# A change to a kernel

A Trainium2 kernel in raw Bass. Each change is traced through the code before it is run; then its result is given, and at the end why.

## The inputs

The reference program's inputs, by name, type and shape:

~~~text
x: float32 [64, 64, 256]
ctx_2048: float32 [64, 64, 256]
L0_xattn_q_w: float32 [256, 2048]
L0_xattn_q_b: float32 [2048]
L0_xattn_k_w: float32 [256, 2048]
L0_xattn_k_b: float32 [2048]
L0_xattn_v_w: float32 [256, 2048]
L0_xattn_v_b: float32 [2048]
L0_xattn_ki_w: float32 [256, 2048]
L0_xattn_ki_b: float32 [2048]
L0_xattn_vi_w: float32 [256, 2048]
L0_xattn_vi_b: float32 [2048]
L0_xattn_o_w: float32 [2048, 256]
L0_xattn_o_b: float32 [256]
L0_xattn_nq_s: float32 [2048]
L0_xattn_nkt_s: float32 [2048]
L0_xattn_nki_s: float32 [2048]
L0_ffn_ln_w: float32 [256]
L0_ffn_ln_b: float32 [256]
L0_ffn_W1: float32 [1024, 256]
L0_ffn_b1: float32 [1024]
L0_ffn_W2: float32 [256, 1024]
L0_ffn_b2: float32 [256]
~~~

## The kernel

This version passes the check below. Parts that the changes do not touch are left out, as marked.

~~~python
from contextlib import ExitStack
import concourse.bass as bass
from concourse import mybir
F32 = mybir.dt.float32
F16 = mybir.dt.float16
BF16 = mybir.dt.bfloat16
I32 = mybir.dt.int32
ALU = mybir.AluOpType
ACT = mybir.ActivationFunctionType
AX_X = mybir.AxisListType.X
P = 128
SEQ = 64
DIM = 256
KC = DIM // P
HEADS = 16
HEAD = 128
INNER = HEADS * HEAD
FF = 4 * DIM
FC = FF // P
TILE = 512
BLOCKS = TILE // P
QUAD = 4
GROUP = 32
EXPONENT = 0x7F800000
ROUNDER = 1.5 * 2.0**23 / 64
LARGEST = 127.0 / 64
LN_EPS = 1e-5
RMS_EPS = 1e-6
RING = 16
class Item:
    def __init__(self, value, first=None, last=None):
        self.value = value
        self.first = value if first is None else first
        self.last = self.first if last is None else last
    def __add__(self, k):
        return Item(self.value + k, self.first + k, self.last + k)
    def exists(self, total):
        inside = 0 <= self.first < total
        assert inside == (0 <= self.last < total), "a loop's turns have the same pieces of work"
        return inside
def passes(high_a, low_a, high_b, low_b):
    return ((high_a, high_b), (high_a, low_b), (low_a, high_b))
def build(nc, x, ctx_in, q_w, q_b, ki_w, ki_b, vi_w, vi_b, o_w, o_b, nq_s, nki_s,
# ... lines 44 to 54 left out
    with ExitStack() as keep:
        def sb(name, shape, dt, stack=keep):
            return stack.enter_context(nc.sbuf_tensor(name, shape, dt))
        def sem(name, stack=keep):
            return stack.enter_context(nc.semaphore(name))
# ... lines 60 to 65 left out
        gram_h = sb("gram_h", [P, 2, KC, DIM], F16)
        gram_l = sb("gram_l", [P, 2, KC, DIM], F16)
        gram_row = sb("gram_row", [P, 2 * DIM], F32)
        gram_const = sb("gram_const", [P, 2], F32)
        vecs = sb("vecs", [P, 5 * HEADS], F32)
        out_bias = sb("out_bias", [P, DIM], F32)
# ... lines 72 to 75 left out
        ident = sb("ident", [P, P], F32)
# ... lines 77 to 82 left out
        bank = [keep.enter_context(nc.psum_tensor(f"bank{i}", [P, 512], F32)) for i in range(8)]
        setup(nc, locals())
        main(nc, locals())
def quantise_constants(eng, sem, base, amax, expo, add, top):
    eng.wait_ge(sem, base)
    eng.tensor_scalar(expo.bitcast(I32), amax.bitcast(I32), EXPONENT, None, ALU.bitwise_and).then_inc(sem, 1)
    eng.wait_ge(sem, base + 1)
    eng.tensor_scalar(add, expo, ROUNDER, None, ALU.mult).then_inc(sem, 1)
    eng.tensor_scalar(top, expo, LARGEST, None, ALU.mult).then_inc(sem, 1)
def grouped(ap):
    return ap.rearrange("p (g e) -> p g e", e=GROUP)
def per_group(ap):
    return ap.unsqueeze(2).to_broadcast([P, ap.shape[1], GROUP])
def setup(nc, k):
    bank = k["bank"]
    ident, ident_b, vecs = k["ident"], k["ident_b"], k["vecs"]
    with ExitStack() as ctx:
        def sb(name, shape, dt):
            return ctx.enter_context(nc.sbuf_tensor(name, shape, dt))
        def sem(name):
            return ctx.enter_context(nc.semaphore(name))
        names = ["k", "q", "v", "o"]
        raw = {n: sb(f"raw_{n}", [P, KC * INNER], F32) for n in names}
        highs = {"k": k["wk_h"], "q": k["wq_h"], "v": k["wv_h"], "o": k["wo_h"]}
        lows = {"k": k["wk_l"], "q": k["wq_l"], "v": k["wv_l"], "o": k["wo_l"]}
        w1_raw = sb("w1_raw", [P, FC * DIM], F32)
        w2_raw = sb("w2_raw", [P, KC * FF], F32)
        amax = sb("amax", [P, 2, FC * DIM // GROUP], F32)
        expo = sb("expo", [P, 2, FC * DIM // GROUP], F32)
        add = sb("add", [P, 2, FC * DIM // GROUP], F32)
        top = sb("top", [P, 2, FC * DIM // GROUP], F32)
        nq_row = sb("nq_row", [P, INNER], F32)
        nk_row = sb("nk_row", [P, INNER], F32)
        vec_rows = sb("vec_rows", [5 * HEADS, HEAD], F32)
        wT = sb("wT", [P, HEADS, DIM], F32)
        ob_row = sb("ob_row", [P, DIM], F32)
        w_q = wT[:].rearrange("p h n -> p (h n)").bitcast(BF16)
        w1_q, w2_q = w_q[:, 0:FC * DIM], w_q[:, FC * DIM:2 * FC * DIM]
        loaded = {n: sem(f"loaded_{n}") for n in names}
        w1_loaded, w2_loaded = sem("w1_loaded"), sem("w2_loaded")
        vec_loaded, rows_loaded, norms_loaded = sem("vec_loaded"), sem("rows_loaded"), sem("norms_loaded")
        masks, ones_set = sem("masks"), sem("ones_set")
        vecs_mm, vecs_ready = sem("vecs_mm"), sem("vecs_ready")
        turned, turned_out = sem("turned"), sem("turned_out")
        gram_mm, gram_hi, gram_lo = sem("gram_mm"), sem("gram_hi"), sem("gram_lo")
        row_mm, row_out = sem("row_mm"), sem("row_out")
        obias_mm, obias_out = sem("obias_mm"), sem("obias_out")
        split_hi, split_lo = sem("split_hi"), sem("split_lo")
        scaled = sem("scaled")
        quant = sem("quant")
        ff_turned, ff_out = sem("ff_turned"), sem("ff_out")
        sources = {"k": "ki_w", "q": "q_w", "v": "vi_w", "o": "o_w"}
        n_turns = HEADS // 2
        QSTEPS = 7
        with nc.Block() as block:
            @block.sync
            def _(sp):
                for i, name in enumerate(("q_b", "ki_b", "nq_s", "nki_s", "vi_b")):
                    sp.dma_start(vec_rows[i * HEADS:(i + 1) * HEADS, :],
                                 k[name].rearrange("(h d) -> h d", d=HEAD)).then_inc(vec_loaded, 16)
                for n in names:
                    width = INNER if n != "o" else DIM
                    sp.dma_start(raw[n][:].rearrange("p (c n) -> p c n", n=width),
                                 k[sources[n]].rearrange("(c p) n -> p c n", p=P)).then_inc(loaded[n], 16)
            @block.scalar
            def _(act):
                for row, name in ((nq_row, "nq_s"), (nk_row, "nki_s")):
                    act.dma_start(row[:], k[name].unsqueeze(0).to_broadcast([P, INNER])).then_inc(norms_loaded, 16)
                act.dma_start(w1_raw[:].rearrange("p (a n) -> p a n", n=DIM),
                              k["W1"].rearrange("(a p) n -> p a n", p=P)).then_inc(w1_loaded, 16)
                act.dma_start(w2_raw[:].rearrange("p (a n) -> p a n", n=FF),
                              k["W2"].rearrange("(a p) n -> p a n", p=P)).then_inc(w2_loaded, 16)
                for row, name in ((ob_row, "o_b"), (k["b1_row"], "b1"), (k["b2_row"], "b2"),
                                  (k["lnw_row"], "ln_w"), (k["lnb_row"], "ln_b")):
                    act.dma_start(row[:], k[name].unsqueeze(0).to_broadcast([P, row.shape[1]])).then_inc(rows_loaded, 16)
                def split(n, i):
                    act.activation(highs[n][:], raw[n][:], ACT.Identity).then_inc(split_hi, 1)
                def turned_evacuation(g):
                    for t in range(1, n_turns, 2):
                        act.wait_ge(turned, g * n_turns + t + 1)
                        act.activation(wT[:, 2 * t:2 * t + 2, :].rearrange("p h n -> p (h n)"),
                                       bank[t % 2][:], ACT.Identity).then_inc(turned_out, 1)
                def gram_high(g):
                    act.wait_ge(gram_mm, g + 1)
                    for c in range(KC):
                        act.activation(k["gram_h"][:, g, c, :], bank[2 + c][:, 0:DIM],
                                       ACT.Identity).then_inc(gram_hi, 1)
                turned_evacuation(0)
                act.wait_ge(gram_mm, 1)
                for c in range(KC):
                    act.activation(k["gram_h"][:, 1, c, :], bank[2 + c][:, 0:DIM], ACT.Identity).then_inc(gram_hi, 1)
                turned_evacuation(1)
                act.wait_ge(loaded["q"], 16)
                split("q", 0)
                act.wait_ge(gram_mm, 2)
                for c in range(KC):
                    act.activation(k["gram_h"][:, 0, c, :], bank[2 + c][:, 0:DIM], ACT.Identity).then_inc(gram_hi, 1)
                act.wait_ge(loaded["v"], 16)
                split("v", 1)
                act.wait_ge(loaded["o"], 16)
                split("o", 2)
                act.wait_ge(scaled, 3)
                split("k", 3)
                for t in range(4):
                    act.wait_ge(ff_turned, t + 1)
                    src = bank[t % 2][:].bitcast(BF16)
                    dst = k["w1T"][:, t, :] if t < 2 else k["w2T"][:, 4 * (t - 2):4 * (t - 1), :].rearrange("p k n -> p (k n)")
                    act.activation(dst, src, ACT.Identity).then_inc(ff_out, 1)
            @block.gpsimd
            def _(pool):
                for t in (k["minus_half"], ident, k["same_batch"]):
                    pool.memset(t[:], -0.5 if t is k["minus_half"] else 0.0).then_inc(ones_set, 1)
                pool.memset(k["spread"][:], 0.0).then_inc(ones_set, 1)
                pool.memset(k["diag_of"][:], 0.0).then_inc(ones_set, 1)
                pool.wait_ge(ones_set, 5)
                pool.affine_select(out=ident[:], in_=ident[:], compare_op=ALU.not_equal, fill=1.0, base=0,
                                   pattern=[[-1, P]], channel_multiplier=1).then_inc(masks, 1)
                pool.wait_ge(masks, 1)
                pool.tensor_copy(ident_b[:], ident[:]).then_inc(masks, 1)
                pool.tensor_copy(k["ident_h"][:], ident[:]).then_inc(masks, 1)
                for b in range(2):
                    rows = slice(b * SEQ, (b + 1) * SEQ)
                    pool.wait_ge(masks, 3 + 4 * b)
                    pool.memset(k["same_batch"][rows, rows], 1.0).then_inc(masks, 1)
                    pool.tensor_copy(k["diag_of"][rows, :], ident[rows, rows]).then_inc(masks, 1)
                    pool.tensor_copy(k["spread"][rows, b, 0:SEQ], ident[rows, rows]).then_inc(masks, 1)
                    pool.tensor_copy(k["spread"][rows, b, SEQ:P], ident[rows, rows]).then_inc(masks, 1)
                pool.wait_ge(masks, 11)
                for i, n in enumerate(("q", "v", "o", "k")):
                    pool.wait_ge(split_hi, i + 1)
                    pool.tensor_tensor(lows[n][:], raw[n][:], highs[n][:], ALU.subtract).then_inc(split_lo, 1)
                pool.wait_ge(split_lo, 4)
            @block.vector
            def _(dve):
                dve.wait_ge(vecs_mm, 1)
                dve.tensor_copy(vecs[:], bank[7][:, 0:5 * HEADS]).then_inc(vecs_ready, 1)
                def turned_evacuation(g):
                    for t in range(0, n_turns, 2):
                        dve.wait_ge(turned, g * n_turns + t + 1)
                        dve.tensor_copy(wT[:, 2 * t:2 * t + 2, :].rearrange("p h n -> p (h n)"),
                                        bank[t % 2][:]).then_inc(row_out, 1)
                def gram_low(order, g):
                    dve.wait_ge(gram_hi, KC * (order + 1))
                    for c in range(KC):
                        dve.tensor_tensor(k["gram_l"][:, g, c, :], bank[2 + c][:, 0:DIM], k["gram_h"][:, g, c, :],
                                          ALU.subtract).then_inc(gram_lo, 1)
                    dve.wait_ge(row_mm, order + 1)
                    dve.tensor_scalar(k["gram_row"][:, g * DIM:(g + 1) * DIM], bank[4][:, 0:DIM], 2.0, None, ALU.mult)
                    dve.tensor_scalar(k["gram_const"][:, g:g + 1], bank[5][:, 0:1], 1.0 / INNER, RMS_EPS,
                                      ALU.mult, ALU.add).then_inc(gram_lo, 1)
                turned_evacuation(0)
                dve.wait_ge(norms_loaded, 32)
                dve.tensor_tensor(nq_row[:], nq_row[:], nk_row[:], ALU.mult).then_inc(scaled, 1)
                gram_low(0, 1)
                turned_evacuation(1)
                dve.wait_ge(scaled, 1)
                dve.wait_ge(loaded["k"], 16)
                dve.wait_ge(turned, n_turns)
                for c in range(KC):
                    part = raw["k"][:, c * INNER:(c + 1) * INNER]
                    dve.tensor_tensor(part, part, nq_row[:], ALU.mult).then_inc(scaled, 1)
                gram_low(1, 0)
                hs = lambda i: vecs[:, i * HEADS:(i + 1) * HEADS]
                dve.tensor_tensor(hs(2), hs(2), hs(3), ALU.mult).then_inc(vecs_ready, 1)
                dve.wait_ge(vecs_ready, 2)
                dve.tensor_tensor(hs(1), hs(1), hs(2), ALU.mult).then_inc(vecs_ready, 1)
                dve.wait_ge(obias_mm, 1)
                dve.wait_ge(rows_loaded, 80)
                dve.tensor_tensor(k["out_bias"][:], bank[6][:, 0:DIM], ob_row[:], ALU.add).then_inc(obias_out, 1)
                for i, (w, wq, arrived) in enumerate(((w1_raw, w1_q, w1_loaded), (w2_raw, w2_q, w2_loaded))):
                    base = QSTEPS * i
                    dve.wait_ge(arrived, 16)
                    dve.tensor_reduce(amax[:, i, :], grouped(w[:]), AX_X, ALU.max,
                                      apply_absolute_value=True).then_inc(quant, 1)
                    quantise_constants(dve, quant, base + 1, amax[:, i, :], expo[:, i, :], add[:, i, :], top[:, i, :])
                    dve.wait_ge(quant, base + 4)
                    dve.tensor_tensor(grouped(w[:]), grouped(w[:]), per_group(add[:, i, :]), ALU.add).then_inc(quant, 1)
                    dve.wait_ge(quant, base + 5)
                    dve.tensor_tensor(grouped(w[:]), grouped(w[:]), per_group(add[:, i, :]), ALU.subtract).then_inc(quant, 1)
                    dve.wait_ge(quant, base + 6)
                    dve.tensor_tensor(grouped(wq), grouped(w[:]), per_group(top[:, i, :]), ALU.min).then_inc(quant, 1)
            @block.tensor
            def _(pe):
                pe.wait_ge(masks, 11)
                pe.wait_ge(vec_loaded, 80)
                pe.transpose(bank[7][:, 0:5 * HEADS], vec_rows[:], ident[0:5 * HEADS, 0:5 * HEADS]).then_inc(vecs_mm, 1)
                pe.wait_ge(vecs_ready, 1)
                for order, (n, vec) in enumerate((("k", 1), ("q", 0))):
                    pe.wait_ge(loaded[n], 16)
                    for t in range(n_turns):
                        done = order * (n_turns // 2) + t // 2
                        if done >= 1:
                            pe.wait_ge(row_out if t % 2 == 0 else turned_out, done)
                        for h in range(2):
                            for c in range(KC):
                                mm = pe.transpose(bank[t % 2][:, (2 * h + c) * P:(2 * h + c + 1) * P],
                                                  raw[n][:, c * INNER + (2 * t + h) * HEAD:c * INNER + (2 * t + h + 1) * HEAD],
                                                  ident[:])
                        mm.then_inc(turned, 1)
                    pe.wait_ge(row_out, (order + 1) * n_turns // 2)
                    pe.wait_ge(turned_out, (order + 1) * n_turns // 2)
                    if order == 1:
                        pe.wait_ge(gram_lo, KC + 1)
                    for c in range(KC):
                        for h in range(HEADS):
                            mm = pe.matmul(bank[2 + c][:, 0:DIM], wT[:, h, c * P:(c + 1) * P], wT[:, h, :],
                                           start=h == 0, stop=h == HEADS - 1)
                    mm.then_inc(gram_mm, 1)
                    for h in range(HEADS):
                        col = vecs[:, vec * HEADS + h:vec * HEADS + h + 1]
                        pe.matmul(bank[4][:, 0:DIM], col.to_broadcast([P, P]), wT[:, h, :],
                                  start=h == 0, stop=h == HEADS - 1)
                    for h in range(HEADS):
                        col = vecs[:, vec * HEADS + h:vec * HEADS + h + 1]
                        mm = pe.matmul(bank[5][:, 0:1], col.to_broadcast([P, P]), col,
                                       start=h == 0, stop=h == HEADS - 1)
                    mm.then_inc(row_mm, 1)
                    if order == 0:
                        pe.wait_ge(gram_hi, KC)
                pe.wait_ge(loaded["o"], 16)
                for h in range(HEADS):
                    mm = pe.matmul(bank[6][:, 0:DIM], vecs[:, 4 * HEADS + h:4 * HEADS + h + 1].to_broadcast([P, P]),
                                   raw["o"][:, h * DIM:(h + 1) * DIM], start=h == 0, stop=h == HEADS - 1)
                mm.then_inc(obias_mm, 1)
                for t in range(4):
                    if t >= 2:
                        pe.wait_ge(ff_out, t - 1)
                    pe.wait_ge(quant, QSTEPS * (t // 2 + 1))
                    dst = bank[t % 2][:].bitcast(BF16)
                    for i in range(8):
                        if t < 2:
                            src = w1_q[:, i * DIM + t * P:i * DIM + (t + 1) * P]
                        else:
                            kk, a = 4 * (t - 2) + i // 2, i % 2
                            src = w2_q[:, a * FF + kk * P:a * FF + (kk + 1) * P]
                        mm = pe.transpose(dst[:, i * P:(i + 1) * P], src, ident_b[:])
                    mm.then_inc(ff_turned, 1)
def main(nc, k):
    (wq_h, wq_l, wk_h, wk_l, wv_h, wv_l, wo_h, wo_l) = (k[n] for n in (
        "wq_h", "wq_l", "wk_h", "wk_l", "wv_h", "wv_l", "wo_h", "wo_l"))
    w1T, w2T, gram_h, gram_l, gram_row, gram_const = (k[n] for n in (
        "w1T", "w2T", "gram_h", "gram_l", "gram_row", "gram_const"))
    vecs, out_bias, b1_row, b2_row, lnw_row, lnb_row = (k[n] for n in (
        "vecs", "out_bias", "b1_row", "b2_row", "lnw_row", "lnb_row"))
    ident, ident_b, ident_h, same_batch, spread, diag_of, minus_half = (k[n] for n in (
        "ident", "ident_b", "ident_h", "same_batch", "spread", "diag_of", "minus_half"))
# ... lines 329 to 331 left out
    with ExitStack() as ctx:
        def sb(name, shape, dt):
            return ctx.enter_context(nc.sbuf_tensor(name, shape, dt))
        def sem(name):
            return ctx.enter_context(nc.semaphore(name))
        def product_bank(j, product):
            return k["bank"][(j + "qvkao".index(product)) % 4]
# ... lines 339 to 397 left out
        def at_tile(turn, per, k):
            return Item(turn.value * per + k, turn.first * per + k, turn.last * per + k)
        def block_of(turn, u, ahead):
            u += ahead
            return at_tile(turn, BLOCKS, u), turn + u // BLOCKS, u % BLOCKS
        def ring(turn, u):
            return x_ring[:, bass.ds((turn.value % (RING // BLOCKS)) * (BLOCKS * DIM) + u * DIM, DIM)]
        def tile_chunk(buf, chunk):
            return buf[:, :, chunk, :]
        def need(eng, semaphore, item, total, per=1, step=None):
            if item.exists(total):
                eng.wait_ge(semaphore, item.value * per + (per if step is None else step))
        def half_count(b, u):
            return b.value * 8 + (16 - 8 * u)
        def prob_halves(parity_, i):
            rows = slice(i * SEQ, (i + 1) * SEQ)
            src = bank_t[rows, :].bitcast(F16).rearrange("p (m q) -> p m q", q=SEQ)
            return p_T[rows, parity_, :, :, :, i, :].rearrange("p s h b q -> p (s h b) q"), src
        def xb_block(u):
            return xb[:, u * DIM:(u + 1) * DIM]
        def move(eng, copy, dst, src, turn, chunk0, done):
            if turn.exists(n_tiles):
                need(eng, xc_lo, at_tile(turn, BLOCKS, BLOCKS - 1), n_blocks)
                copy(dst[:, :, chunk0:chunk0 + KC, :], src[:, :, chunk0:chunk0 + KC, :]).then_inc(done, 1)
        def turns(eng, body):
            for lo, hi in ((0, 1), (1, 2), (2, 3), (3, n_tiles - 2), (n_tiles - 2, n_tiles - 1), (n_tiles - 1, n_tiles)):
                if hi - lo == 1:
                    body(Item(lo))
                else:
                    with eng.Fori(lo, hi) as i:
                        body(Item(i, lo, hi - 1))
            for t in range(n_tiles, n_tiles + 2):
                body(Item(t))
        with nc.Block() as block:
            @block.sync
            def _(sp):
                def load(b, turn, u):
                    if not b.exists(n_blocks):
                        return
                    need(sp, gy_step, b + -2, n_blocks, GY_STEPS, 3)
                    need(sp, y_done, b + -RING, n_blocks)
                    rows = bass.ds(b.value * P, P)
                    sp.dma_start(ring(turn, u), x_rows[rows, :]).then_inc(x_in[u % 2], 16)
                    sp.dma_start(c_in[:, u % 2, :], c_rows[rows, :]).then_inc(c_arr[u % 2], 16)
                for b in range(6):
                    load(*block_of(Item(0), 0, b))
                def body(turn):
                    for u in range(BLOCKS):
                        load(*block_of(turn, u, 6))
                        b, _, v = block_of(turn, u, -8)
                        if b.exists(n_blocks):
                            need(sp, y_done, b, n_blocks)
                            sp.dma_start(out_rows[bass.ds(b.value * P, P), :], y_out[:, v % 2, :]).then_inc(stored[v % 2], 16)
                turns(sp, body)
                for u in range(2):
                    sp.wait_ge(stored[u], 16 * (n_blocks // 2))
            @block.tensor
            def _(pe):
                def project(dst, w_h, w_l, j, chunk0):
                    for c in range(KC):
                        cols = slice(c * INNER + j * HEAD, c * INNER + (j + 1) * HEAD)
                        for i, (w, t) in enumerate(passes(w_h, w_l, xc_h, xc_l)):
                            mm = pe.matmul(dst[:], w[:, cols], tile_chunk(t, chunk0 + c),
                                           start=c == 0 and i == 0, stop=c == KC - 1 and i == 2)
                    return mm
                def q_project(turn, n, j):
                    if n.exists(n_heads):
                        need(pe, v_lo, n + -1, n_heads)
                        if j == 0:
                            need(pe, x_moved, turn, n_tiles, 2)
                        project(product_bank(j, "q"), wq_h, wq_l, j, 0).then_inc(q_mm, 1)
                def k_project(n, j):
                    if n.exists(n_heads):
                        need(pe, av_lo, n + -5, n_heads)
                        project(product_bank(j, "k"), wk_h, wk_l, j, KC).then_inc(k_mm, 1)
# ... lines 473 to 533 left out
                def turn_inputs(b, u):
                    if not b.exists(n_blocks):
                        return
                    need(pe, xn_done, b, n_blocks)
                    pe.wait_ge(c_arr[u % 2], half_count(b, u % 2))
                    need(pe, fs_done, b + -1, n_blocks)
                    for i, src in enumerate((xn, xn, c_in, c_in)):
                        mm = pe.transpose(bank_prep[:, i * P:(i + 1) * P], src[:, u % 2, (i % 2) * P:(i % 2 + 1) * P], ident[:])
                    mm.then_inc(xc_mm, 1)
# ... lines 543 to 552 left out
                def key_factors(b):
                    if b.exists(n_blocks):
                        need(pe, diag_done, b, n_blocks)
                        pe.matmul(bank_prep[:, 0:SEQ], same_batch[:], rk_diag[:], start=True, stop=True).then_inc(fb_mm, 1)
                def spread_factors(b):
                    if b.exists(n_blocks):
                        need(pe, fb_done, b, n_blocks)
                        for i in range(2):
                            mm = pe.matmul(bank_prep[:, i * SEQ:(i + 1) * SEQ], spread[:, i, :], f_block[:],
                                           start=True, stop=True)
                        mm.then_inc(fs_mm, 1)
# ... lines 564 to 590 left out
                def ff_down(b):
                    if b.exists(n_blocks):
                        need(pe, gT_done, b, n_blocks)
                        for c in range(FC):
                            mm = pe.matmul(bank_ff[:, 0:DIM], g_T[:, c * P:(c + 1) * P], w2T[:, c, :],
                                           start=c == 0, stop=c == FC - 1)
                        mm.then_inc(fl2_mm, 1)
# ... lines 598 to 637 left out
                def turned_out(j, i):
                    dst, src = prob_halves(((j - 3) // 2) % 2, i)
                    act.activation(dst, src, ACT.Identity).then_inc(p_out, 1)
# ... lines 641 to 692 left out
                def inputs_high(turn, b, u):
                    if b.exists(n_blocks):
                        need(act, xc_mm, b, n_blocks)
                        need(act, c_moved, turn, n_tiles, 2)
                        act.activation(next_h[:, u, :, :].rearrange("p s t -> p (s t)"), bank_prep[:],
                                       ACT.Identity).then_inc(xc_hi, 1)
# ... lines 699 to 706 left out
                def by_batch(ap):
                    return ap[:].rearrange("p (b t) -> p b t", t=SEQ)
                def over_keys(ap):
                    return ap[:].unsqueeze(2).to_broadcast([P, 8, SEQ])
                def inverse_root(dst, src, cols):
                    return pool.tensor_tensor(dst, src, minus_half[:, 0:cols], ALU.pow)
                def ln_power(b):
                    if b.exists(n_blocks):
                        need(pool, ln_step, b, n_blocks, LN_STEPS)
                        inverse_root(ln_rstd[:], ln_mv[:, 1:2], 1).then_inc(ln_pow, 1)
                def rms_power(b):
                    if b.exists(n_blocks):
                        need(pool, gy_step, b, n_blocks, GY_STEPS)
                        inverse_root(rms[:], ms[:], 2).then_inc(rms_pow, 1)
                def norm_rows(dst, centred, src, mv, rstd, b, step):
                    pool.tensor_tensor(centred, src, mv[:, 0:1].to_broadcast([P, DIM]), ALU.subtract).then_inc(step, 1)
                    need(pool, step, b, n_blocks)
                    return pool.tensor_tensor(dst, centred, rstd[:].to_broadcast([P, DIM]), ALU.mult)
                def block_norm(b, block_turn, u):
                    if b.exists(n_blocks):
                        need(pool, ln_pow, b, n_blocks)
                        need(pool, gy_step, b + -2, n_blocks, GY_STEPS, 3)
                        norm_rows(xn[:, u % 2, :], xn[:, u % 2, :], ring(block_turn, u), ln_mv, ln_rstd, b, xn_step).then_inc(xn_done, 1)
                        need(pool, xn_done, b, n_blocks)
                        x_b = ring(block_turn, u)
                        pool.tensor_tensor(x_b, x_b, out_bias[:], ALU.add).then_inc(xres, 1)
                def inner_norm(b, u):
                    need(pool, fa2_pow, b, n_blocks)
                    norm_rows(ln_out[:], ln_out[:], xb_block(u), g_mv, g_rstd, b, in_step).then_inc(h_step, 1)
                    need(pool, h_step, b, n_blocks, 2, 1)
                    pool.tensor_tensor(ln_out[:], ln_out[:], lnw_row[:], ALU.mult).then_inc(h_step, 1)
                    need(pool, h_step, b, n_blocks, 2)
                    pool.tensor_tensor(h_in[:], ln_out[:], lnb_row[:], ALU.add).then_inc(h_done, 1)
                def round_groups(tmp, src, add, b, step):
                    pool.tensor_tensor(grouped(tmp[:]), grouped(src[:]), per_group(add[:]), ALU.add).then_inc(step, 1)
                    need(pool, step, b, n_blocks, 2, 1)
                    pool.tensor_tensor(grouped(tmp[:]), grouped(tmp[:]), per_group(add[:]), ALU.subtract).then_inc(step, 1)
# ... lines 744 to 808 left out
                def low(dst, src, high, done):
                    dve.tensor_tensor(dst, src, high, ALU.subtract).then_inc(done, 1)
# ... lines 811 to 819 left out
                def inputs_low(b, u):
                    if b.exists(n_blocks):
                        need(dve, xc_hi, b, n_blocks)
                        low(next_l[:, u, :, :].rearrange("p s t -> p (s t)"), bank_prep[:],
                            next_h[:, u, :, :].rearrange("p s t -> p (s t)"), xc_lo)
# ... lines 825 to 839 left out
                def key_diagonal(b):
                    if b.exists(n_blocks):
                        need(dve, rms_pow, b, n_blocks)
                        dve.tensor_scalar(rk_diag[:], diag_of[:], rms[:, 1:2], None, ALU.mult).then_inc(diag_done, 1)
                def factor_block(b):
                    if b.exists(n_blocks):
                        need(dve, fb_mm, b, n_blocks)
                        dve.tensor_scalar(f_block[:], bank_prep[:, 0:SEQ], rms[:, 0:1], float(HEAD) ** -0.5,
                                          ALU.mult, ALU.mult).then_inc(fb_done, 1)
                def factor_store(b, block_turn, u):
                    if b.exists(n_blocks):
                        need(dve, fs_mm, b, n_blocks)
                        at = (block_turn.value % 2) * TILE + u * P
                        dve.tensor_copy(factors[:, bass.ds(at, P)], bank_prep[:, 0:P]).then_inc(fs_done, 1)
# ... lines 854 to 873 left out
                def ff_group_constants(b):
                    if b.exists(n_blocks):
                        need(dve, h_done, b, n_blocks)
                        need(dve, fq_done, b + -1, n_blocks)
                        dve.tensor_reduce(h_amax[:], grouped(h_in[:]), AX_X, ALU.max,
                                          apply_absolute_value=True).then_inc(fq_step, 1)
                        quantise_constants(dve, fq_step, b.value * FQ_STEPS + 1, h_amax[:], h_expo[:], h_add[:], h_top[:])
                def ff_up_out(b, half):
                    if b.exists(n_blocks):
                        need(dve, fl1_mm, b, n_blocks, 2, half + 1)
                        need(dve, gelu_done, b + -1, n_blocks)
                        cols = slice(half * 512, (half + 1) * 512)
                        dve.tensor_tensor(up[:, cols], bank_ff[:], b1_row[:, cols], ALU.add).then_inc(up_done, 1)
                def ff_mid_constants(b):
                    if b.exists(n_blocks):
                        need(dve, gelu_done, b, n_blocks)
                        need(dve, gq_done, b + -1, n_blocks)
                        dve.tensor_reduce(g_amax[:], grouped(act_out[:]), AX_X, ALU.max,
                                          apply_absolute_value=True).then_inc(gq_step, 1)
                        quantise_constants(dve, gq_step, b.value * GQ_STEPS + 1, g_amax[:], g_expo[:], g_add[:], g_top[:])
                def ff_quantised(b, rounded, tmp, top, dst, done):
                    if b.exists(n_blocks):
                        need(dve, rounded, b, n_blocks, 2)
                        dve.tensor_tensor(grouped(dst[:]), grouped(tmp[:]), per_group(top[:]), ALU.min).then_inc(done, 1)
                def ff_out(b, block_turn, u):
                    if not b.exists(n_blocks):
                        return
                    need(dve, fl2_mm, b, n_blocks)
                    dve.tensor_tensor(down[:], bank_ff[:, 0:DIM], b2_row[:], ALU.add).then_inc(out_step, 1)
                    need(dve, out_step, b, n_blocks, OUT_STEPS, 1)
                    need(dve, y_done, b + -1, n_blocks)
                    dve.tensor_tensor(res[:], down[:], xb_block(u), ALU.add).then_inc(out_step, 1)
                def by_batch(ap):
                    return ap[:].rearrange("p (b t) -> p b t", t=SEQ)
# ... lines 908 to 991 left out
_INS = ['x', 'ctx_2048', 'L0_xattn_q_w', 'L0_xattn_q_b', 'L0_xattn_ki_w', 'L0_xattn_ki_b', 'L0_xattn_vi_w',
        'L0_xattn_vi_b', 'L0_xattn_o_w', 'L0_xattn_o_b', 'L0_xattn_nq_s', 'L0_xattn_nki_s', 'L0_ffn_ln_w',
        'L0_ffn_ln_b', 'L0_ffn_W1', 'L0_ffn_b1', 'L0_ffn_W2', 'L0_ffn_b2']
def kernel(**inputs):
# ... lines 996 to 1002 left out
    for name in _INS:
        a = _np.ascontiguousarray(inputs[name])
        arrays[f"in_{name}_dram"] = a
        args.append(nc.dram_tensor(f"in_{name}_dram", a.shape, _mybir.dt.from_np(a.dtype), kind="ExternalInput").ap())
    y = nc.dram_tensor("out_0_dram", inputs["x"].shape, F32, kind="ExternalOutput").ap()
# ... lines 1008 to 1011 left out
~~~

## The check

Each version is built for the chip and then run in the instruction-level simulator with its race detector on. The run must end, and the outputs must be finite and agree with the reference within bounds. A version can fail by a data race, a semaphore race, a deadlock, NaN or inf, wrong values, a read of memory that it has not written, or a refusal by the build. The simulator fills memory that was never written with NaN and refuses most reads of bytes that still belong to an earlier tile.

## Change 1, to the kernel above

~~~diff
--- before.py
+++ after.py
@@ -107,26 +107,31 @@
         lows = {"k": k["wk_l"], "q": k["wq_l"], "v": k["wv_l"], "o": k["wo_l"]}
         w1_raw = sb("w1_raw", [P, FC * DIM], F32)
         w2_raw = sb("w2_raw", [P, KC * FF], F32)
-        amax = sb("amax", [P, 2, FC * DIM // GROUP], F32)
-        expo = sb("expo", [P, 2, FC * DIM // GROUP], F32)
-        add = sb("add", [P, 2, FC * DIM // GROUP], F32)
-        top = sb("top", [P, 2, FC * DIM // GROUP], F32)
+        amax, expo, add, top = (sb(n, [P, FC * DIM // GROUP], F32) for n in ("amax", "expo", "add", "top"))
         nq_row = sb("nq_row", [P, INNER], F32)
         nk_row = sb("nk_row", [P, INNER], F32)
         vec_rows = sb("vec_rows", [5 * HEADS, HEAD], F32)
-        wT = sb("wT", [P, HEADS, DIM], F32)
+        wT = sb("wT", [P, HEADS, DIM + 1], F32)
         ob_row = sb("ob_row", [P, DIM], F32)
-        w_q = wT[:].rearrange("p h n -> p (h n)").bitcast(BF16)
+        corner = sb("corner", [P, P], F32)
+        cols = sb("cols", [P, KC], F32)
+        diag = sb("diag", [P, DIM], F32)
+        squares = sb("squares", [P, 2 * HEADS], F32)
+        square_sum = sb("square_sum", [P, 2], F32)
+        ones = sb("ones", [P, P], F32)
+        w_q = nk_row[:].bitcast(BF16)
         w1_q, w2_q = w_q[:, 0:FC * DIM], w_q[:, FC * DIM:2 * FC * DIM]
         loaded = {n: sem(f"loaded_{n}") for n in names}
         w1_loaded, w2_loaded = sem("w1_loaded"), sem("w2_loaded")
         vec_loaded, rows_loaded, norms_loaded = sem("vec_loaded"), sem("rows_loaded"), sem("norms_loaded")
         masks, ones_set = sem("masks"), sem("ones_set")
-        vecs_mm, vecs_ready = sem("vecs_mm"), sem("vecs_ready")
-        turned, turned_out = sem("turned"), sem("turned_out")
-        gram_mm, gram_hi, gram_lo = sem("gram_mm"), sem("gram_hi"), sem("gram_lo")
-        row_mm, row_out = sem("row_mm"), sem("row_out")
-        obias_mm, obias_out = sem("obias_mm"), sem("obias_out")
+        vecs_mm, vecs_ready, bias_column = sem("vecs_mm"), sem("vecs_ready"), sem("bias_column")
+        squared = sem("squared")
+        turned, turned_even, turned_odd = sem("turned"), sem("turned_even"), sem("turned_odd")
+        gram_mm, corner_out, corner_mm = sem("gram_mm"), sem("corner_out"), sem("corner_mm")
+        gram_hi, gram_lo = sem("gram_hi"), sem("gram_lo")
+        const_mm, obias_mm, obias_out = sem("const_mm"), sem("obias_mm"), sem("obias_out")
+        column_out, diag_out, row_mm, row_out = sem("column_out"), sem("diag_out"), sem("row_mm"), sem("row_out")
         split_hi, split_lo = sem("split_hi"), sem("split_lo")
         scaled = sem("scaled")
         quant = sem("quant")
@@ -134,55 +139,58 @@
         sources = {"k": "ki_w", "q": "q_w", "v": "vi_w", "o": "o_w"}
         n_turns = HEADS // 2
         QSTEPS = 7
+        GRAMS = (("k", 1), ("q", 0))
+        gram_banks = ((bank[2], bank[3]), (bank[4], bank[5]))
+        row_banks = (bank[6], bank[6], bank[7])
+        row_at = (0, DIM, DIM)
         with nc.Block() as block:
             @block.sync
             def _(sp):
-                for i, name in enumerate(("q_b", "ki_b", "nq_s", "nki_s", "vi_b")):
-                    sp.dma_start(vec_rows[i * HEADS:(i + 1) * HEADS, :],
-                                 k[name].rearrange("(h d) -> h d", d=HEAD)).then_inc(vec_loaded, 16)
-                for n in names:
+                def load(n):
                     width = INNER if n != "o" else DIM
                     sp.dma_start(raw[n][:].rearrange("p (c n) -> p c n", n=width),
                                  k[sources[n]].rearrange("(c p) n -> p c n", p=P)).then_inc(loaded[n], 16)
+                load("k")
+                sp.dma_start(w1_raw[:].rearrange("p (a n) -> p a n", n=DIM),
+                             k["W1"].rearrange("(a p) n -> p a n", p=P)).then_inc(w1_loaded, 16)
+                load("q")
+                load("v")
+                sp.dma_start(w2_raw[:].rearrange("p (a n) -> p a n", n=FF),
+                             k["W2"].rearrange("(a p) n -> p a n", p=P)).then_inc(w2_loaded, 16)
+                load("o")
             @block.scalar
             def _(act):
+                for i, name in enumerate(("q_b", "ki_b", "nq_s", "nki_s", "vi_b")):
+                    act.dma_start(vec_rows[i * HEADS:(i + 1) * HEADS, :],
+                                  k[name].rearrange("(h d) -> h d", d=HEAD)).then_inc(vec_loaded, 16)
                 for row, name in ((nq_row, "nq_s"), (nk_row, "nki_s")):
                     act.dma_start(row[:], k[name].unsqueeze(0).to_broadcast([P, INNER])).then_inc(norms_loaded, 16)
-                act.dma_start(w1_raw[:].rearrange("p (a n) -> p a n", n=DIM),
-                              k["W1"].rearrange("(a p) n -> p a n", p=P)).then_inc(w1_loaded, 16)
-                act.dma_start(w2_raw[:].rearrange("p (a n) -> p a n", n=FF),
-                              k["W2"].rearrange("(a p) n -> p a n", p=P)).then_inc(w2_loaded, 16)
                 for row, name in ((ob_row, "o_b"), (k["b1_row"], "b1"), (k["b2_row"], "b2"),
                                   (k["lnw_row"], "ln_w"), (k["lnb_row"], "ln_b")):
                     act.dma_start(row[:], k[name].unsqueeze(0).to_broadcast([P, row.shape[1]])).then_inc(rows_loaded, 16)
-                def split(n, i):
+                def high_parts(n):
                     act.activation(highs[n][:], raw[n][:], ACT.Identity).then_inc(split_hi, 1)
-                def turned_evacuation(g):
+                def turned_evacuation(order):
                     for t in range(1, n_turns, 2):
-                        act.wait_ge(turned, g * n_turns + t + 1)
-                        act.activation(wT[:, 2 * t:2 * t + 2, :].rearrange("p h n -> p (h n)"),
-                                       bank[t % 2][:], ACT.Identity).then_inc(turned_out, 1)
-                def gram_high(g):
-                    act.wait_ge(gram_mm, g + 1)
+                        act.wait_ge(turned, order * n_turns + t + 1)
+                        act.activation(wT[:, 2 * t:2 * t + 2, 0:DIM], bank[t % 2][:].rearrange("p (h n) -> p h n", h=2),
+                                       ACT.Identity).then_inc(turned_odd, 1)
+                def gram_high(order, g):
+                    act.wait_ge(corner_mm, order + 1)
                     for c in range(KC):
-                        act.activation(k["gram_h"][:, g, c, :], bank[2 + c][:, 0:DIM],
+                        act.activation(k["gram_h"][:, g, c, :], gram_banks[order][c][:, 0:DIM],
                                        ACT.Identity).then_inc(gram_hi, 1)
                 turned_evacuation(0)
-                act.wait_ge(gram_mm, 1)
-                for c in range(KC):
-                    act.activation(k["gram_h"][:, 1, c, :], bank[2 + c][:, 0:DIM], ACT.Identity).then_inc(gram_hi, 1)
+                for n in ("q", "v"):
+                    act.wait_ge(loaded[n], 16)
+                    high_parts(n)
+                gram_high(0, 1)
                 turned_evacuation(1)
-                act.wait_ge(loaded["q"], 16)
-                split("q", 0)
-                act.wait_ge(gram_mm, 2)
-                for c in range(KC):
-                    act.activation(k["gram_h"][:, 0, c, :], bank[2 + c][:, 0:DIM], ACT.Identity).then_inc(gram_hi, 1)
-                act.wait_ge(loaded["v"], 16)
-                split("v", 1)
                 act.wait_ge(loaded["o"], 16)
-                split("o", 2)
+                high_parts("o")
                 act.wait_ge(scaled, 3)
-                split("k", 3)
+                high_parts("k")
+                gram_high(1, 0)
                 for t in range(4):
                     act.wait_ge(ff_turned, t + 1)
                     src = bank[t % 2][:].bitcast(BF16)
@@ -194,7 +202,8 @@
                     pool.memset(t[:], -0.5 if t is k["minus_half"] else 0.0).then_inc(ones_set, 1)
                 pool.memset(k["spread"][:], 0.0).then_inc(ones_set, 1)
                 pool.memset(k["diag_of"][:], 0.0).then_inc(ones_set, 1)
-                pool.wait_ge(ones_set, 5)
+                pool.memset(ones[:], 1.0).then_inc(ones_set, 1)
+                pool.wait_ge(ones_set, 6)
                 pool.affine_select(out=ident[:], in_=ident[:], compare_op=ALU.not_equal, fill=1.0, base=0,
                                    pattern=[[-1, P]], channel_multiplier=1).then_inc(masks, 1)
                 pool.wait_ge(masks, 1)
@@ -216,94 +225,115 @@
             def _(dve):
                 dve.wait_ge(vecs_mm, 1)
                 dve.tensor_copy(vecs[:], bank[7][:, 0:5 * HEADS]).then_inc(vecs_ready, 1)
-                def turned_evacuation(g):
+                dve.wait_ge(vecs_ready, 1)
+                dve.tensor_tensor(squares[:], vecs[:, 0:2 * HEADS], vecs[:, 0:2 * HEADS], ALU.mult).then_inc(squared, 1)
+                dve.wait_ge(squared, 1)
+                dve.tensor_reduce(square_sum[:], squares[:].rearrange("p (g h) -> p g h", g=2), AX_X, ALU.add).then_inc(squared, 1)
+                dve.tensor_copy(wT[:, :, DIM], vecs[:, HEADS:2 * HEADS]).then_inc(bias_column, 1)
+                def turned_evacuation(order):
                     for t in range(0, n_turns, 2):
-                        dve.wait_ge(turned, g * n_turns + t + 1)
-                        dve.tensor_copy(wT[:, 2 * t:2 * t + 2, :].rearrange("p h n -> p (h n)"),
-                                        bank[t % 2][:]).then_inc(row_out, 1)
-                def gram_low(order, g):
+                        dve.wait_ge(turned, order * n_turns + t + 1)
+                        dve.tensor_copy(wT[:, 2 * t:2 * t + 2, 0:DIM],
+                                        bank[t % 2][:].rearrange("p (h n) -> p h n", h=2)).then_inc(turned_even, 1)
+                def to_diagonal(i, sources, factor):
+                    if i >= 1:
+                        dve.wait_ge(row_mm, i)
+                    for c, src in enumerate(sources):
+                        dve.tensor_copy(cols[:, c:c + 1], src).then_inc(column_out, 1)
+                    dve.wait_ge(column_out, KC * (i + 1))
+                    for c in range(KC):
+                        dve.tensor_scalar(diag[:, c * P:(c + 1) * P], ident[:], cols[:, c:c + 1], factor,
+                                          ALU.mult, ALU.mult).then_inc(diag_out, 1)
+                def gram_parts(order, g):
+                    dve.wait_ge(gram_mm, order + 1)
+                    first, second = gram_banks[order]
+                    dve.tensor_copy(corner[:], first[:, P:DIM]).then_inc(corner_out, 1)
+                    to_diagonal(order, (first[:, DIM:DIM + 1], second[:, DIM:DIM + 1]), 2.0)
                     dve.wait_ge(gram_hi, KC * (order + 1))
                     for c in range(KC):
-                        dve.tensor_tensor(k["gram_l"][:, g, c, :], bank[2 + c][:, 0:DIM], k["gram_h"][:, g, c, :],
+                        dve.tensor_tensor(k["gram_l"][:, g, c, :], gram_banks[order][c][:, 0:DIM], k["gram_h"][:, g, c, :],
                                           ALU.subtract).then_inc(gram_lo, 1)
-                    dve.wait_ge(row_mm, order + 1)
-                    dve.tensor_scalar(k["gram_row"][:, g * DIM:(g + 1) * DIM], bank[4][:, 0:DIM], 2.0, None, ALU.mult)
-                    dve.tensor_scalar(k["gram_const"][:, g:g + 1], bank[5][:, 0:1], 1.0 / INNER, RMS_EPS,
-                                      ALU.mult, ALU.add).then_inc(gram_lo, 1)
+                    row_to_sbuf(order, k["gram_row"][:, g * DIM:(g + 1) * DIM])
+                def row_to_sbuf(i, dst):
+                    dve.wait_ge(row_mm, i + 1)
+                    dve.tensor_copy(dst, row_banks[i][:, row_at[i]:row_at[i] + DIM]).then_inc(row_out, 1)
+                def quantise_weights(i, w, wq, arrived):
+                    base = QSTEPS * i
+                    dve.wait_ge(arrived, 16)
+                    dve.tensor_reduce(amax[:], grouped(w[:]), AX_X, ALU.max, apply_absolute_value=True).then_inc(quant, 1)
+                    quantise_constants(dve, quant, base + 1, amax[:], expo[:], add[:], top[:])
+                    dve.wait_ge(quant, base + 4)
+                    dve.tensor_tensor(grouped(w[:]), grouped(w[:]), per_group(add[:]), ALU.add).then_inc(quant, 1)
+                    dve.wait_ge(quant, base + 5)
+                    dve.tensor_tensor(grouped(w[:]), grouped(w[:]), per_group(add[:]), ALU.subtract).then_inc(quant, 1)
+                    dve.wait_ge(quant, base + 6)
+                    dve.tensor_tensor(grouped(wq), grouped(w[:]), per_group(top[:]), ALU.min).then_inc(quant, 1)
                 turned_evacuation(0)
                 dve.wait_ge(norms_loaded, 32)
                 dve.tensor_tensor(nq_row[:], nq_row[:], nk_row[:], ALU.mult).then_inc(scaled, 1)
-                gram_low(0, 1)
+                dve.wait_ge(scaled, 1)
+                quantise_weights(0, w1_raw, w1_q, w1_loaded)
+                gram_parts(0, 1)
+                dve.tensor_copy(wT[:, :, DIM], vecs[:, 0:HEADS]).then_inc(bias_column, 1)
                 turned_evacuation(1)
-                dve.wait_ge(scaled, 1)
-                dve.wait_ge(loaded["k"], 16)
-                dve.wait_ge(turned, n_turns)
+                dve.wait_ge(const_mm, 1)
+                dve.tensor_scalar(k["gram_const"][:], bank[7][:, 96:98], 1.0 / INNER, RMS_EPS, ALU.mult,
+                                  ALU.add).then_inc(vecs_ready, 1)
                 for c in range(KC):
                     part = raw["k"][:, c * INNER:(c + 1) * INNER]
                     dve.tensor_tensor(part, part, nq_row[:], ALU.mult).then_inc(scaled, 1)
-                gram_low(1, 0)
+                gram_parts(1, 0)
                 hs = lambda i: vecs[:, i * HEADS:(i + 1) * HEADS]
                 dve.tensor_tensor(hs(2), hs(2), hs(3), ALU.mult).then_inc(vecs_ready, 1)
-                dve.wait_ge(vecs_ready, 2)
+                dve.wait_ge(vecs_ready, 3)
                 dve.tensor_tensor(hs(1), hs(1), hs(2), ALU.mult).then_inc(vecs_ready, 1)
                 dve.wait_ge(obias_mm, 1)
+                to_diagonal(2, (bank[7][:, 100:101], bank[7][:, 101:102]), 1.0)
+                quantise_weights(1, w2_raw, w2_q, w2_loaded)
+                dve.wait_ge(row_mm, 3)
                 dve.wait_ge(rows_loaded, 80)
-                dve.tensor_tensor(k["out_bias"][:], bank[6][:, 0:DIM], ob_row[:], ALU.add).then_inc(obias_out, 1)
-                for i, (w, wq, arrived) in enumerate(((w1_raw, w1_q, w1_loaded), (w2_raw, w2_q, w2_loaded))):
-                    base = QSTEPS * i
-                    dve.wait_ge(arrived, 16)
-                    dve.tensor_reduce(amax[:, i, :], grouped(w[:]), AX_X, ALU.max,
-                                      apply_absolute_value=True).then_inc(quant, 1)
-                    quantise_constants(dve, quant, base + 1, amax[:, i, :], expo[:, i, :], add[:, i, :], top[:, i, :])
-                    dve.wait_ge(quant, base + 4)
-                    dve.tensor_tensor(grouped(w[:]), grouped(w[:]), per_group(add[:, i, :]), ALU.add).then_inc(quant, 1)
-                    dve.wait_ge(quant, base + 5)
-                    dve.tensor_tensor(grouped(w[:]), grouped(w[:]), per_group(add[:, i, :]), ALU.subtract).then_inc(quant, 1)
-                    dve.wait_ge(quant, base + 6)
-                    dve.tensor_tensor(grouped(wq), grouped(w[:]), per_group(top[:, i, :]), ALU.min).then_inc(quant, 1)
+                dve.tensor_tensor(k["out_bias"][:], bank[7][:, DIM:2 * DIM], ob_row[:], ALU.add).then_inc(obias_out, 1)
             @block.tensor
             def _(pe):
+                def row_from_diagonal(i):
+                    pe.wait_ge(diag_out, KC * (i + 1))
+                    pe.matmul(row_banks[i][:, row_at[i]:row_at[i] + DIM], ones[:], diag[:], start=True,
+                              stop=True).then_inc(row_mm, 1)
                 pe.wait_ge(masks, 11)
                 pe.wait_ge(vec_loaded, 80)
                 pe.transpose(bank[7][:, 0:5 * HEADS], vec_rows[:], ident[0:5 * HEADS, 0:5 * HEADS]).then_inc(vecs_mm, 1)
-                pe.wait_ge(vecs_ready, 1)
-                for order, (n, vec) in enumerate((("k", 1), ("q", 0))):
+                pe.wait_ge(squared, 2)
+                pe.matmul(bank[7][:, 96:98], ones[:], square_sum[:], start=True, stop=True).then_inc(const_mm, 1)
+                for order, (n, g) in enumerate(GRAMS):
                     pe.wait_ge(loaded[n], 16)
                     for t in range(n_turns):
                         done = order * (n_turns // 2) + t // 2
                         if done >= 1:
-                            pe.wait_ge(row_out if t % 2 == 0 else turned_out, done)
+                            pe.wait_ge(turned_even if t % 2 == 0 else turned_odd, done)
                         for h in range(2):
                             for c in range(KC):
                                 mm = pe.transpose(bank[t % 2][:, (2 * h + c) * P:(2 * h + c + 1) * P],
                                                   raw[n][:, c * INNER + (2 * t + h) * HEAD:c * INNER + (2 * t + h + 1) * HEAD],
                                                   ident[:])
                         mm.then_inc(turned, 1)
-                    pe.wait_ge(row_out, (order + 1) * n_turns // 2)
-                    pe.wait_ge(turned_out, (order + 1) * n_turns // 2)
-                    if order == 1:
-                        pe.wait_ge(gram_lo, KC + 1)
+                    pe.wait_ge(turned_even, (order + 1) * n_turns // 2)
+                    pe.wait_ge(turned_odd, (order + 1) * n_turns // 2)
+                    pe.wait_ge(bias_column, order + 1)
                     for c in range(KC):
                         for h in range(HEADS):
-                            mm = pe.matmul(bank[2 + c][:, 0:DIM], wT[:, h, c * P:(c + 1) * P], wT[:, h, :],
-                                           start=h == 0, stop=h == HEADS - 1)
+                            mm = pe.matmul(gram_banks[order][c][:, c * P:DIM + 1], wT[:, h, c * P:(c + 1) * P],
+                                           wT[:, h, c * P:DIM + 1], start=h == 0, stop=h == HEADS - 1)
                     mm.then_inc(gram_mm, 1)
+                    pe.wait_ge(corner_out, order + 1)
+                    pe.transpose(gram_banks[order][1][:, 0:P], corner[:], ident[:]).then_inc(corner_mm, 1)
+                    row_from_diagonal(order)
+                pe.wait_ge(loaded["o"], 16)
+                for c in range(KC):
                     for h in range(HEADS):
-                        col = vecs[:, vec * HEADS + h:vec * HEADS + h + 1]
-                        pe.matmul(bank[4][:, 0:DIM], col.to_broadcast([P, P]), wT[:, h, :],
-                                  start=h == 0, stop=h == HEADS - 1)
-                    for h in range(HEADS):
-                        col = vecs[:, vec * HEADS + h:vec * HEADS + h + 1]
-                        mm = pe.matmul(bank[5][:, 0:1], col.to_broadcast([P, P]), col,
-                                       start=h == 0, stop=h == HEADS - 1)
-                    mm.then_inc(row_mm, 1)
-                    if order == 0:
-                        pe.wait_ge(gram_hi, KC)
-                pe.wait_ge(loaded["o"], 16)
-                for h in range(HEADS):
-                    mm = pe.matmul(bank[6][:, 0:DIM], vecs[:, 4 * HEADS + h:4 * HEADS + h + 1].to_broadcast([P, P]),
-                                   raw["o"][:, h * DIM:(h + 1) * DIM], start=h == 0, stop=h == HEADS - 1)
+                        mm = pe.matmul(bank[7][:, 100 + c:101 + c], raw["o"][:, h * DIM + c * P:h * DIM + (c + 1) * P],
+                                       vecs[:, 4 * HEADS + h:4 * HEADS + h + 1], start=h == 0, stop=h == HEADS - 1)
                 mm.then_inc(obias_mm, 1)
+                row_from_diagonal(2)
                 for t in range(4):
                     if t >= 2:
                         pe.wait_ge(ff_out, t - 1)
~~~

### Trace

1. The diff, hunk by hunk.
 - Buffers: `amax, expo, add, top` shrink to `[P, 64]`. `wT` gets row width 257. `corner, cols, diag, squares, square_sum, ones` are new. `w_q` moves from `wT` to `nk_row`. New semaphores: `bias_column, squared, turned_even, turned_odd, corner_out, corner_mm, const_mm, column_out, diag_out`.
 - Bank tables: `gram_banks` are 2,3 and 4,5. `row_banks` are 6,6,7 at columns 0, 256, 256.
 - sync and scalar: DMAs trade queues. ACT does the q and v high parts before `gram_high(0, 1)`, and o and k before `gram_high(1, 0)`.
 - gpsimd: a memset of `ones`, and the wait becomes 6.
 - vector: squares, bias column, corner copy, diagonals, quantisation split in two, count 3 on `vecs_ready`.
 - tensor: upper-triangle grams with a bias column, corner transpose, rows through `ones` and `diag`, obias as columns in bank 7.

2. Space. Per partition, the kept buffers are: weights 65536, `w1T`/`w2T` 8192, grams 4096, `gram_row` 2048, `gram_const` 8, `vecs` 320, `out_bias` 1024, `b1_row` 4096, three rows 3072, and masks about 2816 (shapes partly unseen), about 91208. Setup: raws 65536, W1/W2 16384, `nq_row`/`nk_row` 16384, `wT` 16448, `ob_row` 1024, `vec_rows` 512, constants 1024, `corner` 512, `cols` 8, `diag` 1024, `squares` 128, `square_sum` 8, `ones` 512, which is 119504. The total is about 210712, against about 208 KiB. It fits on this count; the allocation lines left out (60 to 82 in part) keep it from being exact.

3. Does `w_q` fit, and is `nk_row` dead? 2048 fp32 are 4096 bf16, exactly two halves of 2048. The last read of `nk_row` is the product, closed by `dve.wait_ge(scaled, 1)` before `quantise_weights(0, ...)`. For i=0 the counts are reduce 1, expo 2, add/top 4, add 5, subtract 6, min 7. For i=1 they are 8 to 14. The shared constants are rewritten only after waits that cover their earlier readers: the `amax` write follows the waits for 4 to 6, and the expo write waits for 8. PE waits 7 and 14, which agrees.

4. Masks and `ones`. Six memsets raise `ones_set` to 6 before `affine_select`, and PE's `masks` 11 follows that. DVE's reads of `ident` come after `vecs_mm`, which follows the same wait. Both operands are written.

5. Squares. `squared` 1 separates product and reduce, and PE waits 2, after the copy out of bank 7. The matmul puts sums over partitions in columns 96:98, and g=0 is q, as `gram_const` needs. DVE's read waits `const_mm`. `vecs_ready` goes 1, 2 (`gram_const`), 3 (`hs(2)`), so the wait for 3 means `hs(2)` is complete.

6. `wT`. Order 0: `bias_column` 1 precedes the first even evacuation. t=0 has no wait; t=2 waits `turned_even` 1; t=7 waits `turned_odd` 3; then both wait 4. Order 1: t=0 waits `turned_even` 4, t=7 waits 7, then 8. The second bias column is written after DVE's `gram_mm` 1. ACT's new `wT` writes wait for `turned` 10, on transposes issued after the order-0 matmuls; the TensorE page states that matmuls complete in program order. No overwrite is found here.

7. Gram arithmetic. c=0 writes columns 0:257 of the first bank, and c=1 writes 128:257 of the second. Each stays below 512 columns. `corner` is first[:, 128:256]; transposed into second[:, 0:128] it supplies the missing block by symmetry. Column 256 is the weight-bias product; `diag` times `ones` turns it into a row on all partitions, doubled by factor 2.0. The values agree with the old form.

8. Who touches the second gram bank after the corner copy? For order 0, DVE issues
 `dve.tensor_copy(corner[:], first[:, P:DIM]).then_inc(corner_out, 1)`
 and next `to_diagonal(0, (first[:, DIM:DIM + 1], second[:, DIM:DIM + 1]), 2.0)`. With i=0 there is no `row_mm` wait, so it copies bank 2 column 256, then bank 3 column 256. PE runs
 `pe.wait_ge(corner_out, order + 1)` and `pe.transpose(gram_banks[order][1][:, 0:P], corner[:], ident[:])`,
 a write to bank 3. Is the DVE read of bank 3 ordered against it? `corner_out` reaches 1 before that read is issued. `column_out` is waited on by DVE alone. PE's `diag_out` wait sits in `row_from_diagonal`, after the transpose. The read does not wait for `corner_mm` either. Nothing orders the pair in either direction.

9. Do disjoint columns save it? Write 0:128 and read 256 lie in the same 2 KiB bank and on the same partitions. The Trainium skill's PSUM page says that a TensorE write and a VectorE read of one bank and quadrant at once raise `PSUM_COLLISION`, disjoint columns included, and calls for guarding by bank × quadrant. The timing is close too: PE is released as the corner copy ends, with two short DVE copies still to run.

10. Does order 1 differ? `to_diagonal(1, ...)` waits `row_mm` 1, already met, then reads banks 4 and 5 column 256, while PE, released by `corner_out` 2, writes bank 5 columns 0:128. The gap is the same. ACT's `gram_high` waits only `corner_mm`, so its bank reads also have no edge to the DVE column reads. That is a second, weaker instance.

11. Other PSUM sharing. Bank 6 row 1 is written after `diag_out` 4, which DVE raises after `row_to_sbuf(0)`. The obias columns of bank 7 follow that same wait, past the read of 96:98. Row 2 in bank 7 follows `diag_out` 6, after the `column_out` 6 wait that covers both column copies. All of these are ordered. `gram_l` waits `gram_hi` 2 and 4, after ACT's reads.

12. Deadlock and split order. ACT raises `split_hi` for q, v, o, k, which matches Pool's tuple. `gram_high(1, 0)` comes after `scaled` 3, which DVE reaches before `gram_parts(1, 0)`; that needs only `const_mm` and the order-1 transposes. DVE's `gram_hi` 4 then resolves through `corner_mm` 2. PE's `diag_out` 2, 4 and 6 each come before the matching DVE `row_mm` wait. There is no cycle. Scaling `raw["k"]` follows `turned` 15, past the order-0 transposes.

13. Weighing. Arithmetic, counts and liveness hold on the printed lines. The one open place is step 8: PE's corner transpose into bank 3 (then 5) with DVE's column read of that bank, with no semaphore between them, and ACT's reads second. The forecast is a data race of the PSUM bank kind. The remaining doubt is whether the detector treats disjoint columns of one bank as a conflict.

Verdict before the run: it fails with a data race (chance of passing: 32 in 100).

### Result

The version failed with a data race.

~~~text
PsumBankConflict: PSUM bank conflict (core 0): PE WRITE(bank3) and the earlier DVE READ(bank3) both use PSUM bank 3, partitions 0-31, and nothing orders them: the earlier instruction is DVE instruction #19 and engine PE is only synchronized with DVE instructions through #17.
Prior Instruction I-181 : DVE TensorCopy out=[dt.float32@cols_set+1:[[2, 128], [1, 1]]] in=[dt.float32@bank3_set+256:[[512, 128], [1, 1]]]  update:S[column_out]++1
Current Instruction I-324 :  PE Matmult wait:S[corner_out]>=1 out=[dt.float32@bank3_set:[[512, 128], [1, 128]]] in=[dt.float32@ident_set:[[128, 128], [1, 128]], dt.float32@corner_set:[[128, 128], [1, 128]]] start_tensor_calc=True stop_tensor_calc=True is_transpose=True tile_size=(128, 128) tile_position=(0, 0)  update:S[corner_mm]++1
Prior Instruction Traceback:
  File
~~~

## Trying a fix

Step 8 found it: #17 is the corner copy behind `corner_out`, #19 the bank 3 column copy raising `column_out`, unseen by PE's transpose. PE must also await `column_out` 2, then 4, before transposing, which covers banks 3 and 5 and step 10's ACT reads through `corner_mm`.

~~~diff
--- before.py
+++ after.py
@@ -326,4 +326,5 @@
                     mm.then_inc(gram_mm, 1)
                     pe.wait_ge(corner_out, order + 1)
+                    pe.wait_ge(column_out, KC * (order + 1))
                     pe.transpose(gram_banks[order][1][:, 0:P], corner[:], ident[:]).then_inc(corner_mm, 1)
                     row_from_diagonal(order)
~~~

PE now starts the corner transpose only after both column copies, in both orders. DVE needs only `gram_mm` and, for order 1, `row_mm` 1, which PE has already issued, so no cycle arises. The next increments of `column_out` follow `row_mm`, hence follow PE's wait. No buffer grows. What remains is a fault hidden behind the first stop, such as an unseen use in the left-out lines or the tight space total. Chance of passing: 88 in 100.

The patched version passed the check.

The pass confirms the cure in the simulator; the patched version was not run on a chip. Both column copies now end before the transpose, which gives up its overlap with them. "PE must also await" is too strong: issuing the corner copy after the column copies would serve. "DVE needs only `gram_mm`" is false: order 0 also waits `norms_loaded` 32 and `w1_loaded` 16, and order 1 also `gram_hi` 2 and `const_mm` 1. None closes a cycle.

## Why change 1 failed

The Trainium skill's PSUM page gives the rule: two engines' accesses to one bank and quadrant must be ordered, disjoint columns included. Before the change PE refilled the gram banks only after `gram_lo` 3, past DVE's reads. The page measured `PSUM_COLLISION`, with mostly wrong data read, for overlapping accesses, so results on a chip can be wrong when the two overlap; this kernel was not run on one.

The trace in hindsight. The forecast of failure was right, and step 8 decided it.

One side claim is incomplete. Step 12 says that reaching `scaled` 3 "needs only `const_mm` and the order-1 transposes". DVE must first pass `norms_loaded` 32, `w1_loaded` 16, `gram_mm` 1, `gram_hi` 2 and `row_mm` 1 as well; none of these makes a cycle.

The result settles step 13's doubt: disjoint columns of one bank do conflict. Step 2's sum partly rests on left-out allocations.

Step 10's second instance, ACT's `gram_high` reads against DVE's column reads, was not reported by a run. It is absent from the patched version, where `corner_mm` follows PE's `column_out` wait.

To carry over. Before an engine reads or writes a PSUM bank, list every read and write of the same bank and quadrant by another engine, and find what orders each pair. A semaphore increment on one instruction does not cover an access that its engine issues after it, even at other columns; that access needs an ordering of its own.
